# A change to a kernel

A Trainium2 kernel in Tile. Each change is traced through the code before it is run; then its result is given, and at the end why.

## The inputs

From the reference program:

~~~python
kernel_name = 'mk_xattn_seq_d1_seqx_r2_d3dc25'
_drawn_inputs = setup_inputs
def setup_inputs(seed: int=0):
    np.random.seed(seed)
    _w = jnp.asarray
    def _rec_inputs():
        import jax
        import jax.numpy as jnp
        _rk = jax.random.key(seed)
        x = -0.0003929 + 0.9999 * jax.random.normal(jax.random.fold_in(_rk, 1), (8, 512, 1024), jnp.float32)
        _lenS = 512 - jax.random.randint(jax.random.fold_in(_rk, 7), (8,), 0, max(1, 512 // 4) + 1, jnp.int32)
        _lenS2 = 512 - jax.random.randint(jax.random.fold_in(_rk, 8), (8,), 0, max(1, 512 // 4) + 1, jnp.int32)
        _ctx_2048P = jax.random.normal(jax.random.fold_in(_rk, 11), (8, 16, 1024), jnp.float32)
        _ctx_2048c = jax.random.dirichlet(jax.random.fold_in(_rk, 511), 0.3 * jnp.ones((16,), jnp.float32), (8, 512))
        _ctx_2048t = jnp.einsum('bsk,bkd->bsd', _ctx_2048c, _ctx_2048P)
        _ctx_2048t = _ctx_2048t * jax.lax.rsqrt(jnp.mean(jnp.square(_ctx_2048t)) + 1e-12) * 0.953939
        ctx_2048 = 2.81802e-05 + 1.00001 * (_ctx_2048t + 0.3 * jax.random.normal(jax.random.fold_in(_rk, 611), (8, 512, 1024), jnp.float32))
        return (x, ctx_2048)
    x, ctx_2048 = _rec_inputs()
    def _L0_xattn_setup():
        import jax, jax.numpy as jnp
        import numpy as np
        B, C1, C2, N = (8, 512, 512, 1024)
        D = C2 // 8
        key = jax.random.key(seed)
        ks = jax.random.split(key, 8)
        s1 = 1.0 / np.sqrt(C1)
        s2 = 1.0 / np.sqrt(C2)
        return {'x1': jax.random.normal(ks[0], (B, C1, N), jnp.float32), 'x2': jax.random.normal(ks[1], (B, C2, N), jnp.float32), 'Wq': jax.random.uniform(ks[2], (D, C1), jnp.float32, -s1, s1), 'bq': jax.random.uniform(ks[3], (D,), jnp.float32, -s1, s1), 'Wk': jax.random.uniform(ks[4], (D, C2), jnp.float32, -s2, s2), 'bk': jax.random.uniform(ks[5], (D,), jnp.float32, -s2, s2), 'Wv': jax.random.uniform(ks[6], (C1, C2), jnp.float32, -s2, s2), 'bv': jax.random.uniform(ks[7], (C1,), jnp.float32, -s2, s2)}
    _L0_xattn_all = _L0_xattn_setup()
    _L0_xattn_in = {k: v for k, v in _L0_xattn_all.items() if k in ('Wq', 'bq', 'Wk', 'bk', 'Wv', 'bv')}
    del _L0_xattn_all
    return {'x': x, 'ctx_2048': ctx_2048, 'L0_xattn_Wq': _L0_xattn_in['Wq'], 'L0_xattn_bq': _L0_xattn_in['bq'], 'L0_xattn_Wk': _L0_xattn_in['Wk'], 'L0_xattn_bk': _L0_xattn_in['bk'], 'L0_xattn_Wv': _L0_xattn_in['Wv'], 'L0_xattn_bv': _L0_xattn_in['bv']}
def setup_inputs(seed=0):
    import zlib
    import numpy as np
    out = dict(_drawn_inputs(seed))
    spreads = {}
    factors = {'L0_xattn_bq': 2.746, 'L0_xattn_bk': 8.0}
    for name, (base, spread) in spreads.items():
        noise = np.random.default_rng([zlib.crc32(name.encode()), seed]).standard_normal(out[name].shape)
        drawn = base * np.exp(spread * noise) if base else spread * noise
        out[name] = jnp.asarray(drawn.astype(out[name].dtype))
    for name, factor in factors.items():
        out[name] = (out[name] * factor).astype(out[name].dtype)
    return out
~~~

## The kernel

This version passes the check below. Parts that the changes do not touch are left out, as marked.

~~~python
from contextlib import ExitStack
import concourse.bass as bass
import concourse.tile as tile
from concourse import mybir
from concourse.bass import ts
from concourse.bass_isa import ReduceOp
from concourse._compat import with_exitstack
F32 = mybir.dt.float32
AF = mybir.ActivationFunctionType
ALU = mybir.AluOpType
@with_exitstack
def kernel_body(
    ctx: ExitStack,
    tc: tile.TileContext,
    x1: bass.AP,
    x2: bass.AP,
    x2T: bass.AP,
    wqk: bass.AP,
    bqk: bass.AP,
    wvT: bass.AP,
    bv: bass.AP,
    out: bass.AP,
):
    nc = tc.nc
    P = 128
    B, C, N = x1.shape
    D = wqk.shape[3]
    CT = C // P
    H = 512
    MH = N // P // 2
    WARM = 12
    lo, hi = slice(0, D), slice(D, 2 * D)
    const = ctx.enter_context(tc.tile_pool(name="const", bufs=1))
    sb = ctx.enter_context(tc.tile_pool(name="sb", bufs=1))
    dram = ctx.enter_context(
        tc.tile_pool(name="dram", bufs=2, space=bass.MemoryType.DRAM)
    )
    ps_s = ctx.enter_context(
        tc.tile_pool(name="ps_s", bufs=4, space=bass.MemoryType.PSUM)
    )
    ps_a = ctx.enter_context(
        tc.tile_pool(name="ps_a", bufs=1, space=bass.MemoryType.PSUM)
    )
    wqk_sb = const.tile([P, 2, CT, D], F32, name="wqk_sb")
    bqk_sb = const.tile([P, 2], F32, name="bqk_sb")
    wq_sb, wk_sb = wqk_sb[:, 0], wqk_sb[:, 1]
    bq_sb, bk_sb = bqk_sb[:, 0:1], bqk_sb[:, 1:2]
    bv_sb = const.tile([P, CT], F32, name="bv_sb")
    w = {
        k: const.tile([P, 2, C // 2], F32, name=f"w_{k}")
        for k in ("11", "12", "21", "22", "S1", "S2", "S4")
    }
    def load_values():
        for r in range(2):
            for k in range(2):
                nc.sync.dma_start(w[f"{r + 1}{k + 1}"], wvT[r, k])
    def left_sums(a, *ks):
        for k in ks:
            if k == "S3":
                nc.vector.tensor_tensor(a["21"], a["11"], a["21"], ALU.subtract)
                a["S3"] = a["21"]
            elif k == "S4":
                nc.vector.tensor_tensor(a[k], a["12"], a["S2"], ALU.subtract)
            else:
                x, y = {"S1": ("21", "22"), "S2": ("11", "S1")}[k]
                nc.vector.tensor_tensor(a[k], a[x], a[y], ALU.subtract)
    def value_sums(*ks):
        for k in ks:
            out, x, y, op = {
                "S1": ("S1", "21", "22", ALU.add),
                "S2": ("S2", "S1", "11", ALU.subtract),
                "S3": ("21", "11", "21", ALU.subtract),
                "S4": ("S4", "12", "S2", ALU.subtract),
            }[k]
            nc.vector.tensor_tensor(w[out], w[x], w[y], op)
        w["S3"] = w["21"]
    class Batch:
        def __init__(self, b):
            self.b = b
            self.a, self.e, self.t, self.y, self.o = {}, {}, {}, {}, {}
            self.mx, self.top, self.den, self.few, self.rden, self.row = {}, {}, {}, {}, {}, {}
            self.tmp, self.bank = {}, {}
            self.inner = {}
            self.six = 2 <= b < B - 2
            self.one = b >= 1
            self.three = 1 <= b < B - 1
    def load_x(s, x):
        s.x = sb.tile([P, CT, N], F32, tag="x", name=f"x_{s.b}_{x.tensor.name}")
        for c in range(CT):
            nc.sync.dma_start(s.x[:, c, :], x[s.b, ts(c, P), :])
    def load_a(s, *ks):
        for k in ks:
            s.a[k] = sb.tile(
                [P, MH, C // 2], F32, tag=f"a{k}", name=f"a{k}_{s.b}", bufs=1 + (k[0] == "2")
            )
            nc.sync.dma_start(s.a[k], x2T[s.b, int(k[0]) - 1, int(k[1]) - 1])
    def sum_a(s, *ks):
        for k in ks:
            if k != "S3":
                s.a[k] = sb.tile([P, MH, C // 2], F32, tag=f"a{k}", name=f"a{k}_{s.b}")
        left_sums(s.a, *ks)
    def copied_s4(s):
        s.a["S4"] = sb.tile([P, MH, C // 2], F32, tag="aS4", name=f"aS4_{s.b}")
        nc.scalar.mul(s.a["S4"], s.a["S2"], -1.0)
    def add_s4(s):
        nc.gpsimd.dma_start(s.a["S4"], x2T[s.b, 0, 1], accum_op=ALU.add)
    def begin_s1(s):
        s.a["S1"] = sb.tile([P, MH, C // 2], F32, tag="aS1", name=f"aS1_{s.b}")
        nc.scalar.mul(s.a["S1"], s.a["22"], -1.0)
    def end_s1(s):
        nc.gpsimd.dma_start(s.a["S1"], x2T[s.b, 1, 0], accum_op=ALU.add)
    def negate(s, k):
        if k == "S2":
            s.a[k] = sb.tile([P, MH, C // 2], F32, tag="aS2", name=f"aS2_{s.b}")
        else:
            s.a[k] = s.a["21"]
        nc.scalar.mul(s.a[k], s.a["S1" if k == "S2" else "21"], -1.0)
    def add_11(s, k):
        nc.gpsimd.dma_start(s.a[k], x2T[s.b, 0, 0], accum_op=ALU.add)
    def project(s, nm, w_sb, bank=None):
        if bank:
            ps = ps_a.tile([P, H], F32, tag=bank, name=f"ps_{nm}_{s.b}")
        else:
            ps = ps_s.tile([P, H], F32, tag="s", name=f"ps_{nm}_{s.b}")
# ... lines 125 to 134 left out
    def queries(s, bank=None):
        ps = project(s, "q", wq_sb, bank)
        s.q = sb.tile([P, N], F32, tag="q", name=f"q_{s.b}", bufs=2)
        def evict():
            halves = ((0, lo, hi), (1, hi, lo))
            for h, r, o in halves:
                nc.scalar.activation(
                    s.q[r, ts(h, H)], ps[r, :], AF.Identity, bias=bq_sb[r, :]
                )
            for h, r, o in halves:
                nc.sync.dma_start(s.q[o, ts(h, H)], s.q[r, ts(h, H)])
        return evict
    def keys(s, bank=None):
        ps = project(s, "k", wk_sb, bank)
        s.k = sb.tile([P, H], F32, tag="k", name=f"k_{s.b}")
        nc.scalar.activation(s.k, ps, AF.Identity, bias=bk_sb)
    def scores(s, h, i, bank=None, parts=(slice(0, 512),)):
        if i == 0:
            s.e[h] = sb.tile([P, 2, MH, H], F32, tag=f"e{h}", name=f"e_{s.b}_{h}")
        e = s.e[h]
        name = f"{s.b}_{h}_{i}"
        ps = [
            ps_a.tile([P, H], F32, tag=f"{bank}{g}", name=f"ps_s{bank}{g}_{name}")
            if bank else ps_s.tile([P, H], F32, tag="s", name=f"ps_s{g}_{name}")
            for g in range(2)
        ]
        def score(n):
            for g, r in ((0, lo), (1, hi)):
                nc.tensor.matmul(
                    ps[g][:, n], s.k[r, ts(i, P)], s.q[r, ts(h, H)][:, n], start=True, stop=True
                )
        for n in parts:
            score(n)
        def copy(*halves):
            for g in halves or range(2):
                nc.scalar.copy(e[:, g, i, :], ps[g])
        copy.ps, copy.score = ps, score
        return copy
    def fold(s, h, i, kind, op):
        e = s.e[h]
        if i == 1:
            s.mx[h] = sb.tile([P, 2, H], F32, tag="fold", name=f"{kind}_{s.b}_{h}", bufs=2)
        f = s.mx[h]
        nc.vector.tensor_tensor(f, e[:, :, 0, :] if i == 1 else f, e[:, :, i, :], op)
    def folds(s, h, kind, op, to=MH):
        for i in range(1, to):
            fold(s, h, i, kind, op)
            yield
    def fold_halves(s, h, op):
        f = s.mx[h]
        nc.vector.tensor_tensor(f[:, 0, :], f[:, 0, :], f[:, 1, :], op)
    def highest(s, h, halves=True):
        if halves:
            fold_halves(s, h, ALU.max)
        s.top[h] = sb.tile([P, H], F32, tag="top", name=f"top_{s.b}_{h}", bufs=2)
        nc.gpsimd.partition_all_reduce(s.top[h], s.mx[h][:, 0, :], P, ReduceOp.max)
    def total(s, h):
        fold_halves(s, h, ALU.add)
        reduce_total(s, h)
    def sum_1(s):
        t = s.t["T3"]
        s.mx[1] = sb.tile([P, 2, H], F32, tag="fold", name=f"sum_{s.b}_1", bufs=2)
        nc.vector.tensor_tensor(s.mx[1], t[:, 0:2, :], t[:, 2:4, :], ALU.add)
        fold_halves(s, 1, ALU.add)
    def total_1(s):
        sum_1(s)
        reduce_total(s, 1)
    def reduce_total(s, h):
        s.den[h] = sb.tile([P, H], F32, tag="den", name=f"den_{s.b}_{h}", bufs=2)
        nc.gpsimd.partition_all_reduce(s.den[h], s.mx[h][:, 0, :], P, ReduceOp.add)
        s.few[h] = sb.tile([P, H // P], F32, tag="few", name=f"few_{s.b}_{h}", bufs=2)
        nc.gpsimd.dma_start(
            s.few[h], s.den[h][0:1, :].rearrange("o (p f) -> o p f", p=P)
        )
    def invert(s, h):
        nc.vector.reciprocal(s.few[h], s.few[h])
        s.row[h] = row = dram.tile([1, H], F32, tag="row", name=f"row_{s.b}_{h}")
        nc.gpsimd.dma_start(row.rearrange("o (p f) -> (o p) f", p=P), s.few[h])
    def spread(s, h):
        s.rden[h] = s.den[h]
        nc.gpsimd.dma_start(s.rden[h], s.row[h].broadcast_to([P, H]))
    def shares(s, h):
        invert(s, h)
        spread(s, h)
    def first_exponentials(s, g, i):
        e = s.e[0][:, g, i, :]
        nc.vector.tensor_tensor(e, e, s.top[0], ALU.subtract)
        nc.scalar.activation(e, e, AF.Exp)
    def lower(s, h, i):
        e = s.e[h][:, :, i, :]
        top = s.top[h].unsqueeze(1).to_broadcast([P, 2, H])
        nc.vector.tensor_tensor(e, e, top, ALU.subtract)
    def lowers(s, h, of, to):
        for i in range(of, to):
            lower(s, h, i)
            yield
    def exponential(s, h, i):
        e = s.e[h][:, :, i, :]
        nc.scalar.activation(e, e, AF.Exp)
    def exponentials(s, h, i):
        lower(s, h, i)
        exponential(s, h, i)
    def right_sums(t, k):
        x, y = {"T1": ("12", "11"), "T2": ("T1", "22"), "T3": ("22", "12")}[k]
        nc.vector.tensor_tensor(t[k], t[x], t[y], ALU.subtract if k == "T1" else ALU.add)
    def open_t(s):
        for n in ("T1", "T2"):
            s.t[n] = sb.tile([P, MH, H], F32, tag=f"e{n}", name=f"e{n}_{s.b}")
        e0, e1 = s.e[0], s.e[1]
        s.t |= {"11": e0[:, 0], "12": e1[:, 0], "21": e0[:, 1], "22": e1[:, 1]}
        s.t["T3"] = s.t["12"]
    def copy_t4(s, parts=(0, 2)):
        if parts[0] == 0:
            s.t["T4"] = sb.tile([P, MH, H], F32, tag="eT4", name=f"eT4_{s.b}")
        t4 = s.t["T4"]
        for i in parts:
            nc.scalar.mul(t4[:, i : i + 2, :], s.t["21"][:, i : i + 2, :], -1.0)
    def add_t4(s):
        t4 = s.t["T4"]
        for i in (0, 2):
            nc.gpsimd.dma_start(t4[:, i : i + 2, :], s.t["T2"][:, i : i + 2, :], accum_op=ALU.add)
    def sum_t3(s, i):
        t3 = s.t["T3"][:, i : i + 2, :]
        nc.gpsimd.dma_start(t3, s.t["22"][:, i : i + 2, :], accum_op=ALU.add)
    def copy_u6(s, j):
        if j == 0:
            s.tmp[6] = sb.tile([P, 2, H], F32, tag="u6", name=f"uy6_{s.b}")
        nc.scalar.copy(s.tmp[6][:, j, :], s.bank["a", j])
    def copy_u1(s, j):
        if j == 0:
            s.tmp[1] = sb.tile([P, 2, H], F32, tag="y22" if s.six else "yT1", name=f"uy1_{s.b}")
        nc.scalar.copy(s.tmp[1][:, j, :], s.bank["a", j])
    def sum_e(s, *ks):
        order = [(k, i) for i in (0, 2) for k in ks]
        for k, i in order if s.b == 0 else sorted(order):
            right_sums({n: v[:, i : i + 2, :] for n, v in s.t.items()}, k)
    def half_sums(s, part, *ks):
        for k in ks:
            right_sums({n: v[:, part, :] for n, v in s.t.items()}, k)
    def parts_6(s, k0):
        def part(j, k):
            nc.tensor.matmul(
                s.bank["a", j], s.a["S2"][:, k, ts(j, P)], s.t["T2"][:, k, :], start=False, stop=False, skip_group_check=True
            )
# ... lines 279 to 283 left out
        s.tmp[6] = sb.tile([P, 2, H], F32, tag="u6", name=f"uy6_{s.b}")
# ... lines 285 to 288 left out
    def keys_parts(s):
        ps = ps_s.tile([P, H], F32, tag="s", name=f"ps_k_{s.b}")
        s.k = sb.tile([P, H], F32, tag="k", name=f"k_{s.b}")
        def add(*tiles):
            for c in tiles:
                for h, r in ((0, lo), (1, hi)):
                    nc.tensor.matmul(
                        ps[r, :], wk_sb[:, c, :], s.x[:, c, ts(h, H)], start=(c == 0), stop=(c == CT - 1)
                    )
            if c == CT - 1:
                nc.scalar.activation(s.k, ps, AF.Identity, bias=bk_sb)
        return add
    def sum_y(s, k):
        y = s.y
        if k == "T2":
            for n in ("T1", "T2", "T4"):
                y[n] = sb.tile([P, 2, H], F32, tag=f"y{n}", name=f"y{n}_{s.b}")
            nc.vector.tensor_tensor(y["T2"], y["11"], y["T3"], ALU.add)
        else:
            nc.vector.tensor_tensor(y[k], y["22" if k == "T1" else "21"], y["T2"], ALU.subtract)
    HALVES = left, right = slice(0, H // 2), slice(H // 2, H)
    MULT = {
# ... lines 311 to 318 left out
    def o_bank(s, bank):
        return {"a": "c", "c": "a"}[bank] if s.b == B - 1 else bank
    def multiply(s, stage, i, left, right, n_k, hook=None, rows=range(2)):
# ... lines 322 to 327 left out
        for j in rows:
            if opens:
                s.bank[bank, j] = ps_a.tile(
# ... lines 331 to 342 left out
            if i in (1, 6, 5):
                if j == 0:
                    s.tmp[i] = sb.tile([P, 2, H], F32, tag=f"u{i}", name=f"u{stage}{i}_{s.b}")
# ... lines 346 to 348 left out
    def multiply_o1(s):
        for j in range(2):
            s.bank["p", j] = ps = ps_s.tile([P, H], F32, tag="s", name=f"ps_o1{j}_{s.b}")
            for k in range(2):
                nc.tensor.matmul(
                    ps, w["11"][:, k, ts(j, P)], s.y["11"][:, k, :], start=k == 0, stop=False, skip_group_check=True
                )
            s.bank["a", j] = a = ps_a.tile([P, H], F32, tag=f"a{j}", name=f"ps_oa{j}_{s.b}_1")
            nc.scalar.copy(a, ps)
    LEFT = (
# ... lines 359 to 362 left out
    )
    def weave(*streams):
        streams = list(streams)
        while streams:
            for stream in list(streams):
                if next(stream, "end") == "end":
                    streams.remove(stream)
    def singly(*operations):
        for operation in operations:
            operation()
            yield
    def in_turn(*streams):
        for stream in streams:
            yield from stream
    def left_stream(s, i, x, tag):
        v = {f"{p + 1}{q + 1}": x[:, ts(q, MH // 2), ts(p, P)] for p in range(2) for q in range(2)}
        sums = sb.tile([P, 4, MH // 2, P], F32, tag=tag, name=f"aI{i}_{s.b}")
        s.inner[i] = v
        for z, (k, x, y, op) in enumerate(LEFT):
            v[k] = sums[:, z]
            nc.vector.tensor_tensor(v[k], v[x], v[y], op)
            yield
    def inner_left(s, i, x, tag):
        weave(left_stream(s, i, x, tag))
    def right_stream(s, i, x, *tags):
        half = x.shape[1] // 2
        v = {f"{q + 1}{r + 1}": x[:, ts(q, half), ts(r, H // 2)] for q in range(2) for r in range(2)}
        last = 4 // len(tags)
        shape = [P, last, half, H // 2]
        sums = [sb.tile(shape, F32, tag=t, name=f"eI{i}{t}_{s.b}") for t in tags]
        both, t2, t4 = sums[0][:, 0:2], sums[-1][:, last - 2], sums[-1][:, last - 1]
        part = x.rearrange("p (q k) (r n) -> p q k r n", q=2, r=2)
        nc.vector.tensor_tensor(
            both, part[:, :, :, 1, :], part[:, 0].rearrange("p k r n -> p r k n"), ALU.subtract
        )
        s.inner[i, "t"] = v | {"T1": both[:, 0], "T3": both[:, 1], "T2": t2, "T4": t4}
        yield
        nc.vector.tensor_tensor(t2, both[:, 0], v["22"], ALU.subtract)
        yield
        nc.vector.tensor_tensor(t4, v["21"], t2, ALU.add)
        yield
    def inner_right(s, i, x, *tags):
        weave(right_stream(s, i, x, *tags))
    def inner_product(s, i, z, ps, opens, *copies):
        ka, kb, _, _ = MULT[z]
        n_k = s.inner[i][ka].shape[1]
        for k in range(n_k):
            nc.tensor.matmul(
                ps,
                s.inner[i][ka][:, k, :],
                s.inner[i, "t"][kb][:, k, :],
                start=opens and k == 0,
                stop=z in (2, 3, 4) and k == n_k - 1,
                skip_group_check=True,
            )
        for copy in copies:
            nc.scalar.copy(copy, ps)
    def inner_parts(s, i):
        ks = ("third", "chain") if i in ((1, 6, 7) if s.six else (2, 7)) else ("chain", "third")
        of = {k: ps_s.tile([P, H], F32, tag="s", name=f"ps_i{i}{k}_{s.b}")[:, left] for k in ks}
        return of["chain"], of["third"]
    def left_values(i, k):
        x = w[k]
        inner_w[i] = v = {f"{p + 1}{q + 1}": x[:, q : q + 1, ts(p, P)] for p in range(2) for q in range(2)}
        over = k == "11"
        sums = const.tile([P, 4 - over, 1, P], F32, name=f"w_I{k}")
        for z, (k, x, y, op) in enumerate(LEFT[1:] + LEFT[:1]):
            v[k] = v["21"] if over and z == 3 else sums[:, z]
            nc.vector.tensor_tensor(v[k], v[x], v[y], op)
            yield
    ORDER573 = (
        (5, 0), (5, 1), (7, 1), (7, 7), (3, 7), (3, 1), "hook0", (7, 6), (7, 2), (5, 2), (7, 5), (7, 4),
        (3, 6), (3, 2), (7, 3), "seven", (5, 3), (3, 4), (3, 5), (4, 0), (3, 3), "three", (4, 1), (4, 2), (4, 3),
    )
    def multiply_573(s, hook):
        s.inner["o7"], s.inner["o3"] = inner_w["o7"], inner_w["o3"]
        c = [ps_a.tile([P, H], F32, tag=f"c{j}", name=f"ps_oc{j}_{s.b}_7") for j in range(2)]
        chain, third = inner_parts(s, "o7")
        d = [ps_s.tile([P, H], F32, tag="s", name=f"ps_od{j}_{s.b}_3") for j in range(2)]
        for j in range(2):
            s.bank["c", j], s.bank["d", j] = c[j], d[j]
        v = sb.tile([P, 2, H], F32, tag="aI3", name=f"vo73_{s.b}")[:, 0]
        v7, v3, copy = v[:, left], v[:, right], nc.scalar.copy
        u5 = s.tmp[5] = sb.tile([P, 2, H], F32, tag="u5", name=f"uo5_{s.b}")
        u7 = s.tmp[7] = sb.tile([P, 2, H], F32, tag="r", name=f"uo7_{s.b}")
# ... lines 448 to 464 left out
        def complete(b1, v):
            b = b1.rearrange("p (a n) -> p a n", a=2)
            nc.vector.tensor_tensor(b, b, v.unsqueeze(1).to_broadcast([P, 2, H // 2]), ALU.add)
        for x in ORDER573:
            if x == "seven":
                complete(c[1], v7)
                copy(u7[:, 0, :], c[0])
                yield
            elif x == "three":
                copy(u7[:, 1, :], c[1])
                complete(d[1], v3)
                yield
            elif isinstance(x, str):
                hook(int(x[-1]))
            elif x[0] in (5, 4):
                i, jk = x
                j, k = divmod(jk, 2)
# ... lines 482 to 489 left out
                )
                if i == 5 and k == 1:
                    copy(u5[:, j, :], s.bank[bank, j])
            else:
# ... lines 494 to 498 left out
    def multiply_57(s, hook):
        s.inner["o7"] = inner_w["o7"]
        on, fresh = o_bank(s, "a"), o_bank(s, "c")
        bank = [ps_a.tile([P, H], F32, tag=f"{fresh}{j}", name=f"ps_o{fresh}{j}_{s.b}_7") for j in range(2)]
        s.bank[fresh, 0], s.bank[fresh, 1] = b0, b1 = bank
        chain, third = inner_parts(s, "o7")
        if s.one:
            v = sb.tile([P, H], F32, tag="top", name=f"vo7_{s.b}", bufs=2)[:, left]
        else:
            v = sb.tile([P, 2, H], F32, tag="aI3", name=f"vo7_{s.b}")[:, 0, left]
        s.tmp[5] = sb.tile([P, 2, H], F32, tag="u5", name=f"uo5_{s.b}")
        def plain(i, j, *ks):
            ps, (ka, kb) = s.bank[on, j], (("S1", "T1"), ("S4", "22"))[i == 3]
            for k in ks:
                nc.tensor.matmul(
                    ps,
                    w[ka][:, k, ts(j, P)],
                    s.y[kb][:, k, :],
                    start=False,
                    stop=i == 3 and k == 1,
                    skip_group_check=True,
                )
            if i == 5 and 1 in ks:
                nc.scalar.copy(s.tmp[5][:, j, :], ps)
        plain(5, 0, 0, 1)
        inner_product(s, "o7", 1, chain, True, b0[:, left])
        inner_product(s, "o7", 7, third, True, v)
        hook(0)
        plain(5, 1, 0)
        inner_product(s, "o7", 6, chain, False, b1[:, left])
        hook(1)
        inner_product(s, "o7", 2, b0[:, left], False)
        plain(5, 1, 1)
        inner_product(s, "o7", 5, chain, False, b0[:, right])
        inner_product(s, "o7", 4, b1[:, left], False)
        nc.scalar.copy(b1[:, right], chain)
        plain(3, 0, 0)
        inner_product(s, "o7", 3, b0[:, right], False)
        plain(3, 0, 1)
        plain(3, 1, 0, 1)
        def complete():
            b = b1.rearrange("p (a n) -> p a n", a=2)
            nc.vector.tensor_tensor(b, b, v.unsqueeze(1).to_broadcast([P, 2, H // 2]), ALU.add)
        return complete
    def multiply_seeded(s, i, v_tag, hooks={}, bank=None):
        bank = bank or MULT[i][2]
        def fresh(j):
            s.bank[bank, j] = ps = ps_a.tile(
                [P, H], F32, tag=f"{bank}{j}", name=f"ps_y{bank}{j}_{s.b}_{i}"
            )
            return ps
        b0 = fresh(0)
        chain, third = inner_parts(s, i)
        if v_tag == "top" or s.b == B - 1 and v_tag == "r":
            v = sb.tile([P, H], F32, tag="top", name=f"v{i}_{s.b}", bufs=2)[:, left]
        else:
            v = sb.tile([P, 2, H], F32, tag=v_tag, name=f"v{i}_{s.b}")[:, 0, left]
        seeded = s.six and i == 5
        if seeded:
            nc.scalar.copy(third, s.v6)
        def step(z, ps, opens, out=None, of=None):
            inner_product(s, i, z, ps, opens)
            if out is not None:
                nc.scalar.copy(out, of)
            if z in hooks:
                hooks[z]()
        step(1, chain, True, b0[:, left], chain)
        step(7, third, not seeded, v, third)
        if s.six and i == 6:
            s.v6 = v
        b1 = fresh(1)
        step(6, chain, False, b1[:, left], chain)
        step(2, b0[:, left], False)
        step(5, chain, False, b0[:, right], chain)
        step(4, b1[:, left], False, b1[:, right], chain)
        step(3, b0[:, right], False)
        def complete(b1=b1):
            b = b1.rearrange("p (a n) -> p a n", a=2)
            nc.vector.tensor_tensor(b, b, v.unsqueeze(1).to_broadcast([P, 2, H // 2]), ALU.add)
        return complete
# ... lines 579 to 590 left out
    def multiply_41(s):
        s.inner["o1"] = inner_w["o1"]
        last = s.b == B - 1
        *inner, four0, four1 = (
            ps_s.tile([P, H], F32, tag="s", name=f"ps_i4{k}_{s.b}")
# ... lines 596 to 598 left out
        c, a = (
            [ps_a.tile([P, H], F32, tag=f"{k}{j}", name=f"ps_o{k}{j}_{s.b}_1") for j in range(2)] for k in (to, grow)
# ... lines 601 to 603 left out
        if last:
            v = sb.tile([P, H], F32, tag="top", name=f"v41_{s.b}", bufs=2)
        else:
            v = sb.tile([P, 2, H], F32, tag="r", name=f"v41_{s.b}")[:, 0]
# ... lines 608 to 639 left out
        def complete(b1, v):
            b = b1.rearrange("p (a n) -> p a n", a=2)
            nc.vector.tensor_tensor(b, b, v.unsqueeze(1).to_broadcast([P, 2, H // 2]), ALU.add)
# ... lines 643 to 662 left out
        complete(four1, v4)
    def join_67(s):
        nc.vector.tensor_tensor(s.tmp[6], s.tmp[6], s.tmp[7], ALU.add)
    def copy_7(s, j):
        if j == 0:
            s.tmp[7] = sb.tile([P, 2, H], F32, tag="u1", name=f"uy7_{s.b}")
        nc.scalar.mul(s.tmp[7][:, j, :], s.bank["c", j], -1.0)
    def evict_t3(s):
        s.y["T3"] = y = sb.tile([P, 2, H], F32, tag="y12", name=f"yT3_{s.b}")
        for j in range(2):
            nc.vector.tensor_tensor(
                y[:, j, :], s.tmp[7][:, j, :], s.bank["c", j], ALU.subtract
            )
    def scale_y(s, *ks):
        for k in ks:
            rden = s.rden[k in ("T3", "22")].unsqueeze(1).to_broadcast([P, 2, H])
            nc.vector.tensor_tensor(s.y[k], s.y[k], rden, ALU.mult)
    RESULT = {"11": ("c", 1), "22": ("c", 5), "12": ("a", None), "21": ("c", 6)}
    def evict_y(s, k):
        bank, add = RESULT[k]
        if k == "21" and s.one:
            bank = "four"
        if k == "22":
            bank, add = "a", 6
        s.y[k] = y = sb.tile([P, 2, H], F32, tag=f"y{k}", name=f"y{k}_{s.b}")
        for j in (1, 0) if bank == "four" else range(2):
            if k == "21":
                nc.vector.tensor_tensor(y[:, j, :], s.tmp[add][:, j, :], s.bank[bank, j], ALU.subtract)
            else:
                nc.vector.tensor_tensor(y[:, j, :], s.bank[bank, j], s.tmp[add][:, j, :], ALU.add)
    def block(s, k, x):
        r, h = int(k[0]) - 1, int(k[1]) - 1
        return x[s.b, 2 * r * P : 2 * (r + 1) * P, ts(h, H)].rearrange("(t p) n -> p t n", p=P)
    def add_x1(s, k):
        nc.gpsimd.dma_start(s.tmp[RESULT[k][1]], block(s, k, x1), accum_op=ALU.add)
    def with_x1(s, k, j):
        r, h = int(k[0]) - 1, int(k[1]) - 1
        x = s.x[:, 2 * r + j, ts(h, H)]
        nc.vector.tensor_tensor(x, x, s.tmp[RESULT[k][1]][:, j, :], ALU.add)
    def evict_o(s, k, hook=None):
        bank, add = RESULT[k] if k != "11" else ("c" if s.one else "p", None)
        if bank != "p":
            bank = o_bank(s, bank)
        if s.three and k in ("12", "22"):
            bank, add = ("d", 5) if k == "12" else ("a", 7)
        r, h = int(k[0]) - 1, int(k[1]) - 1
        def bias(j):
            return bv_sb[:, 2 * r + j : 2 * r + j + 1]
        if s.b == B - 1:
            for j in range(2):
                o = s.x[:, 2 * r + j, ts(h, H)]
                nc.vector.scalar_tensor_tensor(o, s.bank[bank, j], bias(j), o, ALU.add, ALU.add)
                nc.sync.dma_start(out[s.b, ts(2 * r + j, P), ts(h, H)], o)
            return
        if add is None:
            o = sb.tile([P, 2, H], F32, tag="u1" if k == "11" else "r", name=f"r{k}_{s.b}")
            for j in range(2):
                nc.scalar.activation(o[:, j, :], s.bank[bank, j], AF.Identity, bias=bias(j))
                if hook:
                    hook(j)
        else:
            u = s.tmp[add]
            o = sb.tile([P, 2, H], F32, tag="y12", name=f"o{k}_{s.b}") if k == "21" else u
            for j in range(2):
                nc.vector.scalar_tensor_tensor(
                    o[:, j, :], s.bank[bank, j], bias(j), u[:, j, :], ALU.add, ALU.add
                )
        def leave():
            if k != "21":
                nc.gpsimd.dma_start(o, block(s, k, x1), accum_op=ALU.add)
            nc.sync.dma_start(block(s, k, out), o)
        if hook is None and k in ("12", "22"):
            return leave
        leave()
    def finish(s):
        bank = o_bank(s, "c")
        tiles = (
            (0, slice(0, H), s.bank[bank, 0], False),
            (1, left, ps_a.tile([P, H], F32, tag=f"{o_bank(s, 'a')}0", name="ps_last1"), True),
            (1, right, ps_s.tile([P, H], F32, tag="s", name="ps_last2"), True),
# ... lines 743 to 760 left out
    def add_tile(s, h, i):
        nc.gpsimd.dma_start(s.mx[h], s.e[h][:, :, i, :], accum_op=ALU.add)
    def copy_first(s, h):
        s.mx[h] = sb.tile([P, 2, H], F32, tag="fold", name=f"sum_{s.b}_{h}", bufs=2)
        nc.scalar.copy(s.mx[h], s.e[h][:, :, 0, :])
    def sums(s, h):
        for i in range(1, MH):
            fold(s, h, i, "sum", ALU.add)
        total(s, h)
    def head_queries(s, x_sb, h, n, bank=None):
        if bank:
            ps = ps_a.tile([P, H], F32, tag=bank, name=f"ps_q_{s.b}_{h}")
        else:
            ps = ps_s.tile([P, H], F32, tag="s", name=f"ps_q_{s.b}_{h}")
        def add(*tiles):
            for c in tiles:
                for r in (lo, hi):
                    nc.tensor.matmul(
                        ps[r, n], wq_sb[:, c, :], x_sb[:, c, ts(h, H)][:, n], start=(c == 0), stop=(c == CT - 1)
                    )
            if c == CT - 1:
                nc.scalar.activation(s.q[:, ts(h, H)][:, n], ps[:, n], AF.Identity, bias=bq_sb)
        return add
    def head_keys(s, n, bank):
        ps = ps_a.tile([P, H], F32, tag=bank, name=f"ps_k{bank}_{s.b}")
        def add(*tiles):
            for c in tiles:
                for h, r in ((0, lo), (1, hi)):
                    nc.tensor.matmul(
                        ps[r, n], wk_sb[:, c, :], s.x[:, c, ts(h, H)][:, n], start=(c == 0), stop=(c == CT - 1)
                    )
            if c == CT - 1:
                nc.scalar.activation(s.k[:, n], ps[:, n], AF.Identity, bias=bk_sb)
        return add
    def head(s):
        s.q = sb.tile([P, N], F32, tag="q", name=f"q_{s.b}", bufs=2)
        s.k = sb.tile([P, H], F32, tag="k", name=f"k_{s.b}")
        x1_sb = sb.tile([P, CT, N], F32, tag="x", name="x1_head")
        x2_sb = sb.tile([P, 2, MH, H], F32, tag="e1", name="x2_head")
# ... lines 800 to 804 left out
        warm = sb.tile([P, P], F32, tag="y22", name="warm")
        nc.vector.memset(warm, 0.0)
        ps = ps_a.tile([P, H], F32, tag="a0", name="ps_warm")
# ... lines 808 to 825 left out
        tiles = range(CT)
# ... lines 827 to 830 left out
        s.mx[0] = f = sb.tile([P, 2, H], F32, tag="fold", name=f"max_{s.b}_0", bufs=2)
# ... lines 832 to 867 left out
    def head_second(s, n):
        scores(s, 1, 3)()
        fold(s, 1, 2, "max", ALU.max)
        value_sums("S1", "S2")
        fold(s, 1, 3, "max", ALU.max)
        queries(n)()
        load_x(n, x2)
        highest(s, 1)
        sum_a(s, "S2")
        for i in range(MH - 1):
            exponentials(s, 1, i)
    def scores_and(n, h, i_bank, bank, project):
        for i in range(MH):
            scores(n, h, i, bank if i == i_bank else None)()
        return project()
    def nothing():
        pass
    def period(s, n, nn, nnn):
        late = s.b >= 1
        five = late and n is not None
        def first(i, rows=range(2)):
            multiply(s, "y", i, s.a, s.t, MH, rows=rows)
        def second(i):
            if i == 1:
                multiply_o1(s)
            else:
                multiply(s, "o", i, w, s.y, 2)
        def next_queries():
            evict = queries(nn, "c0")
            load_x(nn, x2)
            if late:
                return evict
            evict()
        def next_keys():
            keys(nn)
            if nnn:
                load_x(nnn, x1)
        def scores_0():
            then = scores_and(n, 0, 1, "c", next_queries if nn else nothing)
            if s.six:
                copy_u6(s, 0)
                copy_u6(s, 1)
                nc.gpsimd.dma_start(s.tmp[6], s.tmp[1], accum_op=ALU.add)
                add_t4(s)
                weave(folds(n, 0, "max", ALU.max), right_stream(s, 7, s.t["T3"], "yT1", "yT2"))
                highest(n, 0)
            elif s.b:
                weave(folds(n, 0, "max", ALU.max), right_stream(s, 7, s.t["T3"], "yT1", "yT2"))
                highest(n, 0)
            return then
        def add_exponential(i):
            exponential(n, 0, i)
            add_tile(n, 0, i)
        def while_11(j):
            if not five:
                if j:
                    early_s2()
            elif j == 0 and nn:
                add_exponential(3)
        def while_57(j):
            if nn:
                exponential(n, 1, j)
            elif j == 0:
                add_exponential(3)
            else:
                exponential(n, 1, 0)
        def early_s2():
            negate(n, "S2")
            add_11(n, "S2")
        def first_sum():
            copy_first(n, 0)
            add_tile(n, 0, 1)
        if not s.t:
            open_t(s)
        if s.b == 0:
            multiply(s, "y", 1, s.a, s.t, MH, hook=lambda: negate(s, "S3"))
            add_11(s, "S3")
            head_second(s, n)
            half_sums(s, slice(0, 1), "T1", "T2")
            half_sums(s, slice(1, 2), "T1", "T2")
            exponentials(s, 1, MH - 1)
            half_sums(s, slice(2, 3), "T1", "T2")
            copied_s4(s)
            add_s4(s)
            copy_t4(s)
            half_sums(s, slice(3, 4), "T1", "T2")
            fold(s, 0, 3, "sum", ALU.add)
            load_a(n, "11")
            weave(left_stream(s, 5, s.a["S1"], "i2"))
            first(2)
            total(s, 0)
            evict_y(s, "11")
            more_keys = keys_parts(n)
            more_keys(0, 1)
            parts_6(s, 0)
            more_keys(2, 3)
            load_x(nn, x1)
            parts_6(s, 2)
            sum_e(s, "T3")
            weave(right_stream(s, 5, s.t["T1"], "y21", "u5"))
            total_1(s)
            add_t4(s)
# ... lines 970 to 993 left out
        else:
# ... lines 995 to 1019 left out
            complete_2 = multiply_seeded(
                s, 2, "yT1" if s.six else "y22", {5: lambda: copy_u1(s, 0), 4: lambda: copy_u1(s, 1)}
            )
            if n is None:
                copy_t4(s)
                add_t4(s)
                sum_a(s, "S4")
                inner_left(s, 4, s.a["22"], "a12")
            if s.b > 1:
                total_1(s)
            complete_2()
            evict_y(s, "11")
            if early or n is None:
                invert(s, 0)
            if n is None:
                spread(s, 0)
            if s.six:
                multiply_seeded(s, 6, "top", {6: lambda: copy_t4(s, (0,)), 4: lambda: copy_t4(s, (2,))})
            else:
# ... lines 1039 to 1042 left out
            if n:
                weave(left_stream(s, 7, s.a["S3"], "yT4"))
            if s.six:
                weave(*sums_5)
            else:
                if n:
                    sum_a(s, "S4")
                if s.b == 1:
                    total_1(s)
            if n:
                evict_q = scores_0()
                spread(s, 0)
            if n is None:
                weave(right_stream(s, 7, s.t["T3"], "yT1", "yT2"), left_stream(s, 3, s.a["S4"], "aI3"))
            complete_5 = multiply_seeded(
                s, 5, "r" if s.six else "top", {6: evict_q} if five and nn else {}, "a"
            )
            complete_5()
            if s.b > 1:
                shares(s, 1)
            if n is None:
                for leave in s.leave:
                    leave()
            if n:
                sums_3 = right_stream(s, 3, s.t["22"], "eT1")
                next(sums_3)
                if s.b == 1:
                    shares(s, 1)
                weave(left_stream(s, 3, s.a["S4"], "aI3"), sums_3)
                lower(n, 0, 0)
            else:
                inner_right(s, 3, s.t["22"], "eT1")
            complete_7 = multiply_seeded(s, 7, "y12")
            complete_7()
            hooks = {7: lambda: copy_7(s, 1)}
            if n:
                hooks |= {6: lambda: exponential(n, 0, 0), 4: lambda: exponential(n, 0, 1)}
            copy_7(s, 0)
            if n:
                lower(n, 0, 1)
            if n and nn is None:
                scale_y(s, "11")
                inner_right(s, "o1", s.y["11"], "i2")
            complete_3 = multiply_seeded(s, 3, "r", hooks, "c")
            if n is None:
                scale_y(s, "11")
                inner_right(s, "o1", s.y["11"], "i2")
            join_67(s)
            evict_y(s, "22")
            if n is None:
                inner_right(s, 4, s.t["T4"], "eT2")
            sums_4 = (left_stream(s, 4, s.a["22"], "a12"), right_stream(s, 4, s.t["T4"], "eT2"))
            if n:
                weave(*sums_4)
            complete_3()
            evict_t3(s)
        if n:
            if s.b:
                load_a(n, "11")
            if nn is None:
                load_x(n, x1)
            if nn:
                scores_and(n, 1, 2, "a", nothing)
            else:
# ... lines 1107 to 1112 left out
            if s.b == 0:
                exponential(n, 0, 0)
            elif nn:
                first_sum()
            if nn:
                begin_s1(n)
                end_s1(n)
                next_keys()
        if five and nn is None:
            scale_y(s, "T3")
            fold(n, 1, 1, "max", ALU.max)
            sum_y(s, "T2")
            fold(n, 1, 2, "max", ALU.max)
        elif five:
            scale_y(s, "11")
            weave(
                right_stream(s, "o1", s.y["11"], "i2"),
                in_turn(singly(lambda: scale_y(s, "T3")), folds(n, 1, "max", ALU.max, 2)),
            )
            sum_y(s, "T2")
            fold(n, 1, 2, "max", ALU.max)
            scale_y(s, "22")
        else:
            if late:
                scale_y(s, "T3", "22")
            sum_y(s, "T2")
            if s.b == 0:
                sum_y(s, "T1")
        hooks = {}
        if s.b == 0:
            hooks = {6: lambda: exponential(n, 0, 1), 4: lambda: copy_first(n, 0)}
        if five:
            fold(n, 1, 3, "max", ALU.max)
            products = multiply_41(s)
            next(products)
            highest(n, 1)
            next(products, None)
            if nn is None:
                first_sum()
                begin_s1(n)
                end_s1(n)
        elif late:
            weave(multiply_41(s))
        else:
            multiply_seeded(s, 4, "r", hooks)()
        if n:
            load_a(n, "12")
        if nn:
            load_a(nn, "21", "22")
        evict_y(s, "21")
        scale_y(s, "21")
        if n is None:
            sum_y(s, "T1")
        if five:
            if nn is None:
                scale_y(s, "22")
            sum_y(s, "T1")
            weave(
                in_turn(lowers(n, 0, 2, MH), lowers(n, 1, 0, 2)),
                in_turn(right_stream(s, "o7", s.y["T3"], "eT1"), right_stream(s, "o3", s.y["22"], "eT2")),
            )
        if s.b == 0:
            add_tile(n, 0, 1)
            sum_y(s, "T4")
        if n is None:
            sum_y(s, "T4")
            inner_right(s, "o7", s.y["T3"], "eT1")
        if s.b == 0:
            second(1)
        if s.b == 0:
            exponentials(n, 0, 2)
            exponentials(n, 0, 3)
            add_tile(n, 0, 2)
            weave(folds(n, 1, "max", ALU.max))
            highest(n, 1)
            value_sums("S3", "S4")
            weave(left_values("o7", "21"))
        second(6)
        if five:
            add_exponential(2)
        if s.b == 0:
            add_tile(n, 0, 3)
# ... lines 1195 to 1199 left out
        if s.b == 0:
            lower(n, 1, 0)
            lower(n, 1, 1)
        second(2)
        evict_o(s, "11", while_11 if n else None)
        if n:
            if five:
                sums_1 = left_stream(n, 1, n.a["11"], "i2")
                next(sums_1)
                weave(sums_1, singly(lambda: lower(n, 1, 2), lambda: sum_y(s, "T4")))
        if late:
            if s.three:
                parts = multiply_573(s, while_57)
                next(parts)
            else:
                complete_7 = multiply_57(s, lambda j: None)
            if five:
                while_57(1)
                if nn is None:
                    exponential(n, 1, 1)
                exponential(n, 1, 2)
                early_s2()
        else:
            second(5)
        if s.b == 0:
            exponential(n, 1, 0)
            exponential(n, 1, 1)
        if s.b == 0:
            exponentials(n, 1, 2)
        if n is None:
            for k in ("21", "22"):
                for j in range(2):
                    with_x1(s, k, j)
        if s.three:
            next(parts)
        elif late:
            complete_7()
        else:
            second(7)
        leave = evict_o(s, "22")
        if five:
            exponentials(n, 1, 3)
        if five:
            open_t(n)
            if nn:
                sum_e(n, "T1")
                sum_t3(n, 0)
                sum_t3(n, 2)
        if five:
            leave()
        if s.b == 0:
            exponentials(n, 1, 3)
            inner_left(n, 1, n.a["11"], "i2")
        if n:
            weave(
                in_turn(
                    right_stream(n, 1, n.e[0][:, 0], "yT1", "yT2"), right_stream(n, 2, n.e[0][:, 1], "eT4")
                ),
                left_stream(n, 2, n.a["12"], "aI3" if n.six else "aS4"),
            )
            if s.b == 0:
                second(3)
            last = evict_o(s, "12")
            if five:
                negate(n, "S3")
                add_11(n, "S3")
            n.leave = [last] if five else [leave, last]
            if s.three:
                next(parts, None)
            else:
                second(4)
            total(n, 0)
            evict_o(s, "21")
        else:
            evict_o(s, "12")
            finish(s)
    inner_w = {}
# ... lines 1277 to 1281 left out
_OUT = (8, 512, 1024)
def kernel(x, ctx_2048, L0_xattn_Wq, L0_xattn_bq, L0_xattn_Wk, L0_xattn_bk, L0_xattn_Wv, L0_xattn_bv):
# ... lines 1284 to 1298 left out
    for name, a in laid.items():
        a = _np.ascontiguousarray(a)
        arrays[f"in_{name}_dram"] = a
        args.append(nc.dram_tensor(f"in_{name}_dram", a.shape, mybir.dt.from_np(a.dtype), kind="ExternalInput").ap())
    args.append(nc.dram_tensor("out_0_dram", _OUT, F32, kind="ExternalOutput").ap())
# ... lines 1304 to 1308 left out
~~~

## The check

Each version is built for the chip and then run in the instruction-level simulator with its race detector on. The run must end, and the outputs must be finite and agree with the reference within bounds. A version can fail by a data race, a semaphore race, a deadlock, NaN or inf, wrong values, a read of memory that it has not written, or a refusal by the build. The simulator fills memory that was never written with NaN and refuses most reads of bytes that still belong to an earlier tile. Tile gives a tile its slot at its first write; tiles of one tag take their slots in the order in which the code first writes them, while other ready work may be reordered; a deadlock over slots is found when the kernel is built.

## Change 1, to the kernel above

~~~diff
--- before.py
+++ after.py
@@ -431,8 +431,8 @@
             nc.vector.tensor_tensor(v[k], v[x], v[y], op)
             yield
     ORDER573 = (
-        (5, 0), (5, 1), (7, 1), (7, 7), (3, 7), (3, 1), "hook0", (7, 6), (7, 2), (5, 2), (7, 5), (7, 4),
-        (3, 6), (3, 2), (7, 3), "seven", (5, 3), (3, 4), (3, 5), (4, 0), (3, 3), "three", (4, 1), (4, 2), (4, 3),
+        (5, 0), "hook0", (5, 1), (7, 1), (7, 7), (3, 7), (3, 1), "hook1", (7, 6), (7, 2), (5, 2), (7, 5), (3, 6),
+        (3, 2), (7, 4), (5, 3), "hook2", (7, 3), "seven", (3, 4), (3, 5), (4, 0), (3, 3), "three", (4, 1), (4, 2), (4, 3),
     )
     def multiply_573(s, hook):
         s.inner["o7"], s.inner["o3"] = inner_w["o7"], inner_w["o3"]
@@ -472,8 +472,8 @@
                 yield
             elif x == "three":
                 copy(u7[:, 1, :], c[1])
+                yield
                 complete(d[1], v3)
-                yield
             elif isinstance(x, str):
                 hook(int(x[-1]))
             elif x[0] in (5, 4):
@@ -924,13 +924,10 @@
                     early_s2()
             elif j == 0 and nn:
                 add_exponential(3)
-        def while_57(j):
-            if nn:
-                exponential(n, 1, j)
-            elif j == 0:
+        def while_573(j):
+            exponential(n, 1, j + (nn is None))
+            if nn is None and j == 0:
                 add_exponential(3)
-            else:
-                exponential(n, 1, 0)
         def early_s2():
             negate(n, "S2")
             add_11(n, "S2")
@@ -1057,6 +1054,9 @@
             complete_5 = multiply_seeded(
                 s, 5, "r" if s.six else "top", {6: evict_q} if five and nn else {}, "a"
             )
+            if n:
+                sums_3 = right_stream(s, 3, s.t["22"], "eT1")
+                weave(sums_3)
             complete_5()
             if s.b > 1:
                 shares(s, 1)
@@ -1064,12 +1064,11 @@
                 for leave in s.leave:
                     leave()
             if n:
-                sums_3 = right_stream(s, 3, s.t["22"], "eT1")
-                next(sums_3)
                 if s.b == 1:
                     shares(s, 1)
-                weave(left_stream(s, 3, s.a["S4"], "aI3"), sums_3)
-                lower(n, 0, 0)
+                inner_left(s, 3, s.a["S4"], "aI3")
+                for i in range(3):
+                    lower(n, 0, i)
             else:
                 inner_right(s, 3, s.t["22"], "eT1")
             complete_7 = multiply_seeded(s, 7, "y12")
@@ -1079,7 +1078,7 @@
                 hooks |= {6: lambda: exponential(n, 0, 0), 4: lambda: exponential(n, 0, 1)}
             copy_7(s, 0)
             if n:
-                lower(n, 0, 1)
+                lower(n, 0, 3)
             if n and nn is None:
                 scale_y(s, "11")
                 inner_right(s, "o1", s.y["11"], "i2")
@@ -1146,6 +1145,7 @@
             products = multiply_41(s)
             next(products)
             highest(n, 1)
+            inner_right(s, "o7", s.y["T3"], "eT1")
             next(products, None)
             if nn is None:
                 first_sum()
@@ -1168,8 +1168,8 @@
                 scale_y(s, "22")
             sum_y(s, "T1")
             weave(
-                in_turn(lowers(n, 0, 2, MH), lowers(n, 1, 0, 2)),
-                in_turn(right_stream(s, "o7", s.y["T3"], "eT1"), right_stream(s, "o3", s.y["22"], "eT2")),
+                lowers(n, 1, 0, 2),
+                right_stream(s, "o3", s.y["22"], "eT2"),
             )
         if s.b == 0:
             add_tile(n, 0, 1)
@@ -1209,16 +1209,10 @@
                 weave(sums_1, singly(lambda: lower(n, 1, 2), lambda: sum_y(s, "T4")))
         if late:
             if s.three:
-                parts = multiply_573(s, while_57)
+                parts = multiply_573(s, while_573)
                 next(parts)
             else:
                 complete_7 = multiply_57(s, lambda j: None)
-            if five:
-                while_57(1)
-                if nn is None:
-                    exponential(n, 1, 1)
-                exponential(n, 1, 2)
-                early_s2()
         else:
             second(5)
         if s.b == 0:
@@ -1231,18 +1225,20 @@
                 for j in range(2):
                     with_x1(s, k, j)
         if s.three:
+            lower(n, 1, 3)
             next(parts)
-        elif late:
-            complete_7()
-        else:
-            second(7)
-        leave = evict_o(s, "22")
-        if five:
-            exponentials(n, 1, 3)
+            leave = evict_o(s, "22")
+            exponential(n, 1, 3)
+            early_s2()
+        else:
+            if late:
+                complete_7()
+            else:
+                second(7)
+            leave = evict_o(s, "22")
         if five:
             open_t(n)
             if nn:
-                sum_e(n, "T1")
                 sum_t3(n, 0)
                 sum_t3(n, 2)
         if five:
@@ -1268,6 +1264,8 @@
                 next(parts, None)
             else:
                 second(4)
+            if five and nn:
+                sum_e(n, "T1")
             total(n, 0)
             evict_o(s, "21")
         else:
~~~

### Trace

1. The hunks in order.
 - `ORDER573`: hook0 moves forward, hook1 and hook2 are new, and (3,6), (3,2), (5,3) move. Banks c, d, a and the inner parts are touched.
 - "three": the `yield` now comes before `complete(d[1], v3)`.
 - `while_57` becomes `while_573`, with index `j + (nn is None)` into `e[1]`.
 - `right_stream(s, 3, …, "eT1")` runs before `complete_5`.
 - `lower(n, 0, i)` for i = 1 and 2 moves ahead of product 7, and `lower(n, 0, 3)` goes after `copy_7(s, 0)`.
 - `inner_right(s, "o7", …, "eT1")` moves between the two steps of `multiply_41`.
 - The weave keeps `lowers(n, 1, 0, 2)` and the "o3" stream.
 - The block of exponentials and `early_s2` after 573 goes away.
 - `lower(n, 1, 3)` precedes the second `next(parts)`; `exponential(n, 1, 3)` and `early_s2` follow `evict_o(s, "22")`.
 - `sum_e(n, "T1")` moves from before `sum_t3` to after the last `next(parts, None)`.

2. `ORDER573`. Is an entry lost, or a chain reordered? For 7 the order is 1, 7, 6, 2, 5, 4, 3 both before and after. For 3 it is 7, 1, 6, 2, 4, 5, 3 both times. For 5 and 4 it is 0, 1, 2, 3. Now (3,6) precedes (7,4). The (3,1) group already stood between (7,1) and (7,6), so the chains of 3 and 7 were already open together. The lines that choose the banks are left out, so nothing is concluded from this move.

3. "three". The new order is `copy(u7[:, 1, :], c[1])`, `yield`, `complete(d[1], v3)`. The generator stops at "seven" on the first `next(parts)` and at "three" on the second. It resumes only at `next(parts, None)`. What reads d[1] between? With `s.three`, `evict_o(s, "12")` takes `bank, add = ("d", 5)`, and `last = evict_o(s, "12")` stands before `next(parts, None)`. So its `scalar_tensor_tensor` reads `s.bank["d", 1]` before v3 is added. Tile orders by program order, so the later add changes a bank whose content has already left. Output block 12, j = 1, lacks v3 for batches 1 to 6. Values are wrong but finite, on every schedule.

4. `while_573` with `nn` present (s.b = 1..5). Hooks 0, 1, 2 give `exponential(n, 1, 0)`, then 1, then 2. Tiles 0 and 1 are lowered by `lowers(n, 1, 0, 2)`, and tile 2 by `singly(lambda: lower(n, 1, 2), …)` before 573 starts. Tile 3 is lowered after the first `next(parts)` and exponentiated after `evict_o(s, "22")`. Each tile is lowered once and then exponentiated once; this case is sound.

5. `while_573` with `nn is None`. B = 8, s.b = 6, n.b = 7, and `s.three` is true since 1 <= 6 < 7, so `multiply_573` runs. Hook 0 does `exponential(n, 1, 1)` and `add_exponential(3)`. Hook 1 does `exponential(n, 1, 2)`. Hook 2 does `exponential(n, 1, 3)`. "hook2" stands before "seven", so it runs inside the first `next(parts)`. `lower(n, 1, 3)` comes only after that call, and `exponential(n, 1, 3)` follows again.
 Could tile 3 have been lowered earlier? The passing code had `exponentials(n, 1, 3)` at the end for every `five` case, which lowers and then exponentiates; an unseen earlier lowering would have made two there. So tile 3 holds raw scores at hook 2.
 Tile 0 is also missed. It came from `while_57(1)`, which with `nn is None` called `exponential(n, 1, 0)`. That call is removed, and no printed line replaces it.

6. How large does tile 3 become? It becomes exp(exp(raw) − top). The weights Wq and Wk are uniform within ±1/sqrt(512), so each contributes variance 1/(3·512) over 512 channels, and x and ctx have spread near 1. Entries of q and k therefore have spread near 0.58, and k gains from bk times 8. A score sums 64 products, giving a spread of about 2.5 to 3.
 Tile 3 covers 2 × 128 keys by 512 queries, so scores of 6 and more occur. With raw = 6 and top = 12: exp(6) = 403, minus 12 is 391, and exp(391) is far above the fp32 limit, reached near 88.7. The result is inf. Per-element subtraction of top cannot prevent it, because exp(raw) outgrows top.

7. Where do those infs go? `e[1]` tile 3 supplies `t["12"]` and `t["22"]` of batch 7. `T3` joins the column sum in `sum_1`, and the reciprocal of inf is 0. The values also feed the products, where inf meets inf of the other sign in the Winograd sums. By the arithmetic alone, NaN or inf would reach batch 7's outputs.

8. `sums_3` move: does `eT1` still hold something needed? Its earlier tile is `s.t["T1"]`, which product 5 reads; `multiply_seeded(s, 5, …)` is issued before the new first write. `complete_5` touches only b1 and v. Product 5 has no hook on VectorE, so VectorE waits for TensorE without a cycle. Not a fault.

9. The "o7" stream in `eT1`: its source `y["T3"]` has been written by `evict_t3` and scaled in both `five` branches. The former `eT1` tile is read by product 3, issued before `multiply_41`. "o3" keeps `eT2`, still after product 4. This closes.

10. The lowers of `e[0]`: `highest(n, 0)` is in `scores_0`, earlier; tiles 0 and 1 are exponentiated in the hooks of product 3, after their lowers. `top` has two buffers, and the earlier reads only release its slots sooner.

11. `sum_e(n, "T1")` for n.b = 2..6. `open_t` sets `s.t["T3"] = s.t["12"]`, the same bytes. `sum_t3` adds `t["22"]` into them in place. T1 = `t["12"] − t["11"]` was computed before that and is now computed after, so it becomes 12 + 22 − 11. No line restores `t["12"]`. A second finite fault, met from batch 2.

12. Ranking. Steps 3 and 11 are certain and yield finite wrong values, visible only in the comparison with the reference. Step 5 is equally certain and produces inf in batch 7, which fails the finiteness test ahead of any bound. No printed slot order suggests a deadlock, and Tile orders the moved accesses by their dependencies. The forecast is a run that ends with NaN or inf, from the exponential of tile 3 taken before its lowering at s.b = 6, with wrong values in earlier batches besides.

Verdict before the run: it produces NaN or inf (chance of passing: 2 in 100).

### Result

The version deadlocked.

~~~text
DeadlockException: Deadlock detected!
Tile aI2_2_1305 (needed by I-1306, InstTensorTensor from kernel.py::383) is waiting for a slot of tag 'aI3' of pool 'sb' (bufs=1); all of that tag's slots are held by vo73_1_1250.
If the tiles on a line above must be live at the same time, raise bufs= for their tag or give some of them another tag.
  line 1302, in kernel: with _tile.TileContext(nc) as tc:
~~~

## Trying a fix

At s.b = 1, `vo73_1` holds the one `aI3` slot. Its last read, `complete(d[1], v3)`, now follows the second `yield`, so it is issued only at `next(parts, None)`. Before that, `left_stream(n, 2, ...)` first writes `aI2_2` into `aI3`, since n.b = 2 is six. That write waits for a release that depends on a later instruction. The moved `yield` set this off, and also step 3's wrong sum. The repair here issues that read before the second pause; a second slot alone would leave `evict_o(s, "12")` reading too early. Two other order slips are mended: step 5's shifted exponential index, and step 11's T1, which needs `t["12"]` before `sum_t3` changes it. Moving `sum_t3` down keeps the late `sum_e`.

~~~diff
--- before.py
+++ after.py
@@ -473,6 +473,6 @@
             elif x == "three":
                 copy(u7[:, 1, :], c[1])
+                complete(d[1], v3)
                 yield
-                complete(d[1], v3)
             elif isinstance(x, str):
                 hook(int(x[-1]))
@@ -926,5 +926,5 @@
                 add_exponential(3)
         def while_573(j):
-            exponential(n, 1, j + (nn is None))
+            exponential(n, 1, j)
             if nn is None and j == 0:
                 add_exponential(3)
@@ -1239,7 +1239,4 @@
         if five:
             open_t(n)
-            if nn:
-                sum_t3(n, 0)
-                sum_t3(n, 2)
         if five:
             leave()
@@ -1267,4 +1264,6 @@
             if five and nn:
                 sum_e(n, "T1")
+                sum_t3(n, 0)
+                sum_t3(n, 2)
             total(n, 0)
             evict_o(s, "21")
~~~

The last read of `vo73_1` now precedes the write of `aI2_2`, and d[1] is complete before its eviction. Hooks 0 to 2 exponentiate tiles 0 to 2 after their lowers, and tile 3 follows its own lower. T1 is formed before T3 overwrites `t["12"]`. The tile count is unchanged. The remaining risks are the left-out bank lines behind the new `ORDER573` and an unseen user of `eT1`; both seem small, so a pass is likely. Chance of passing: 79 in 100.

The patched version passed the check.

The pass confirms that the patched version builds and meets the check; it was not run on a chip. The patch cures the slot wait. It gives up one part of the change, issuing `complete(d[1], v3)` after `evict_o(s, "22")`; the late `sum_e` stays. By the printed order, a further pause resumed after `evict_o(s, "22")` and before the weave with `left_stream` should also free the slot in time; that form was not run. The hook and `sum_t3` hunks were not tested alone, so neither is proven.

## Why change 1 failed

The deciding rule is that a tag with `bufs=1` gives its slot to the next tile only once the last use of the tile that holds it has finished; where an engine's order is fixed, as under `tc.manual_schedule` here, the build deadlocks if that use is written behind the next tile's first write on the same engine. The check says that a tile takes its slot at its first write, and the message shows that write waiting because `vo73_1` still holds the only slot. Before the change, `complete` preceded the yield, so v3's last read came ahead of `left_stream`.

On a chip. The build stops while the instructions are being ordered, so no program exists and nothing reaches a chip.

The trace in hindsight. Step 12 said "No printed slot order suggests a deadlock", yet no step listed the users of `aI3`. Its forecast of a run that ends with NaN or inf is false too, since the build stopped before any run. Step 3 found that `complete(d[1], v3)` had moved past later code, but followed only d[1] and not the tile that v3 lies in. Two printed lines showed it: `vo73` tagged `aI3`, and `left_stream` with `"aI3" if n.six else "aS4"` ahead of `next(parts, None)`.

Step 3's stale d[1], step 5's missed tile 0 and tile 3 exponentiated before its lowering, and step 11's T1 taken after `sum_t3` follow from the printed lines. No run showed their values, since the first build stopped and the patched version mends all of them at once. Step 6's overflow rests on estimated score sizes and is not run either.

To carry over. When a change moves a `yield` in a generator so that a tile's last read comes later, list every first write of the same tag between the old and the new place of that read, with `bufs` and the batch conditions that choose the tag.
